# Modulated attention block followed by six windowed-attention and gated feed-forward layers

A Trainium2 kernel in raw Bass, and a series of changes to it. Each change is traced through the code, then its result is given.

The kernel first loads `X`, builds the modulation rows `mod`, and forms a layer-normalised projection in chunks whose query and key results are split into three bfloat16 parts and stored in DRAM. A full attention over 16 heads of width 8 follows, then a loop over `NT` = 8 token tiles that projects the attention output, saves the residual in `x_mid` and writes the normalised tile back to `X`. `layers` then runs 48 pipelined steps (six layers of eight tiles) of windowed attention and a feed-forward part, with `Ring` handing out four PSUM slots and recording the last reader of each. The last section loads `x_mid` again and adds it to the gated `X`. Every engine has its own instruction stream, and order between them comes from counting semaphores wrapped in `Count`, with `all_engine_barrier` between sections.

## The inputs

The reference program's inputs, by name, type and shape:

~~~text
L0_attn_X: float32 [4, 1024, 128]
L0_attn_Wq: float32 [128, 128]
L0_attn_bq: float32 [128]
L0_attn_Wk: float32 [128, 128]
L0_attn_bk: float32 [128]
L0_attn_Wv: float32 [128, 128]
L0_attn_bv: float32 [128]
L0_attn_Wo: float32 [128, 128]
L0_attn_bo: float32 [128]
L0_ffn_Wqkv: float32 [6, 128, 3072]
L0_ffn_q_scale: float32 [6, 64]
L0_ffn_k_scale: float32 [6, 64]
L0_ffn_Wo: float32 [6, 1024, 128]
L0_ffn_ln_g: float32 [6, 128]
L0_ffn_ln_b: float32 [6, 128]
L0_ffn_W1: float32 [6, 128, 682]
L0_ffn_b1: float32 [6, 682]
L0_ffn_W2: float32 [6, 341, 128]
L0_ffn_b2: float32 [6, 128]
L0_c: float32 [4, 128]
L0_wmod: float32 [128, 768]
~~~

## The kernel

This version passes the check below. Parts that the changes do not touch are left out, as marked.

~~~python
from contextlib import ExitStack
import numpy as np
import concourse.bass as bass
from concourse import mybir
F32 = mybir.dt.float32
BF16 = mybir.dt.bfloat16
F32R = mybir.dt.float32r
ALU = mybir.AluOpType
ACT = mybir.ActivationFunctionType
AX = mybir.AxisListType
P = 128
B, S, D = 4, 1024, 128
NT = S // P
H, DH = 16, 8
NL = 6
LH, LD = 16, 64
INNER = LH * LD
WIN = 32
FF = int(D * 4 * 2 / 3)
LN_EPS = 1e-5
MASKED = -1e30
QB = 64
KB = QB + WIN
CH = [(c * P, min(P, FF - c * P)) for c in range((FF + P - 1) // P)]
NPART = 3
NPROD = NPART * NPART * DH
MROW = 96
KROWS = MROW + 2
GH = 4
NG = B * H // GH
VW = 32
class Count:
    def __init__(self, sem, per=1):
        self.sem, self.per = sem, per
    def at(self, n, k=None):
        k = self.per if k is None else k
        if isinstance(n, tuple):
            base, off = n
            return base * self.per + (self.per * off + k)
        return self.per * n + k
    def wait(self, engine, n, k=None):
        engine.wait_ge(self.sem, self.at(n, k))
def build(nc, ins, out):
    pe, act, dve, pool, sp = nc.tensor, nc.scalar, nc.vector, nc.gpsimd, nc.sync
    whole = ExitStack()
    def sb(ctx, name, shape, dt=F32):
        return ctx.enter_context(nc.sbuf_tensor(name, shape, dt))
    def ps(ctx, name, shape, dt=F32):
        return ctx.enter_context(nc.psum_tensor(name, shape, dt))
    def count(ctx, name, per=1):
        return Count(ctx.enter_context(nc.semaphore(name)), per)
    X = sb(whole, "X", [P, B, NT, D])
    ident = sb(whole, "ident", [P, P])
    ident_b = sb(whole, "ident_b", [P, P], BF16)
    ones = sb(whole, "ones", [P, P])
    gate_b = sb(whole, "gate_b", [P, B, D])
    spare = sb(whole, "spare", [P, 1])
    x_mid = nc.dram_tensor("x_mid", [P, B, NT, D], F32, kind="Internal").ap()
    parts_d = [nc.dram_tensor(f"parts_{n}", [B, NPART, P, S], BF16, kind="Internal").ap() for n in "qk"]
    x_dram = ins["X"].rearrange("b (t p) c -> p b t c", p=P)
    out_dram = out.rearrange("b (t p) c -> p b t c", p=P)
    first = ExitStack()
    mod = sb(first, "mod", [P, 6, B, D])
    VA = sb(first, "VA", [P, B, NT, H, DH + 1])
    AO = sb(first, "AO", [P, B, NT, D])
    woT = sb(first, "woT", [P, D])
    rows = sb(first, "rows", [1, 2, D])
    with ExitStack() as c:
        cT = sb(c, "cT", [P, B])
        wmod = sb(c, "wmod", [P, 6 * D])
        sig = sb(c, "sig", [P, 3, B])
        modT = sb(c, "modT", [P, 6, B])
        tmp = sb(c, "tmp", [P, 2, 2, B])
        diag = sb(c, "diag", [P, 6, B, D])
        p_mod = ps(c, "p_mod", [P, 6, B])
        p_bc = ps(c, "p_bc", [P, 6, B, D])
        s_in = count(c, "s_in", 16)
        s_cst = count(c, "s_cst")
# ... lines 79 to 83 left out
        s_mc = count(c, "s_mc")
        for dst, src in ((cT[:, :], ins["cT"]), (wmod[:, :], ins["wmod"]), (X[:, :, :, :], x_dram),
                         (woT[:, :], ins["woT"]), (rows[:, 0, :], ins["bv"]), (rows[:, 1, :], ins["bo"])):
            sp.dma_start(dst, src).then_inc(s_in.sem, 16)
        pool.memset(ident[:, :], 0.0).then_inc(s_cst.sem, 1)
        pool.memset(ones[:, :], 1.0).then_inc(s_cst.sem, 1)
        pool.memset(VA[:, :, :, :, DH:DH + 1], 1.0).then_inc(s_cst.sem, 1)
        pool.wait_ge(s_cst.sem, 3)
        pool.affine_select(out=ident[:, :], in_=ident[:, :], compare_op=ALU.not_equal, fill=1.0,
                           base=0, pattern=[[-1, P]], channel_multiplier=1).then_inc(s_cst.sem, 1)
        act.wait_ge(s_in.sem, 16 * 6)
        act.activation(sig[:, 0, :], cT[:, :], ACT.Exp, scale=-1.0).then_inc(s_e.sem, 1)
        n_v = 0
        def step(ins_):
            nonlocal n_v
            n_v += 1
            ins_.then_inc(s_v.sem, 1)
            dve.wait_ge(s_v.sem, n_v)
        dve.wait_ge(s_cst.sem, 4)
        step(dve.tensor_copy(ident_b[:, :], ident[:, :]))
        dve.wait_ge(s_e.sem, 1)
        step(dve.tensor_scalar_add(sig[:, 1, :], sig[:, 0, :], 1.0))
# ... lines 106 to 122 left out
        for j in range(6):
# ... lines 124 to 126 left out
            s_dg.wait(pe, j)
            pe.matmul(p_bc[:, j, :, :], ones[:, :], diag[:, j, :, :], start=True, stop=True).then_inc(s_bc.sem, 1)
            s_bc.wait(act, j)
            act.activation(mod[:, j, :, :], p_bc[:, j, :, :], ACT.Copy).then_inc(s_mc.sem, 1)
# ... lines 131 to 133 left out
    CT = 4
    NC = B * NT // CT
    with ExitStack() as c:
# ... lines 137 to 168 left out
        act.wait_ge(s_w.sem, 16 * 5)
        def layernorm(n, b, u, fresh):
            for j in range(CT):
                i = dve.bn_stats(stats[:, u, j, :], X[:, b, CT * u + j, :])
            i.then_inc(s_ln.sem, 1)
            s_ln.wait(dve, n, 1)
            dve.memset(spare[:, :], 0.0)
            for j in range(CT):
                i = dve.bn_aggr(mv[:, u, j, :], stats[:, u, j, :])
            i.then_inc(s_ln.sem, 1)
            s_ln.wait(dve, n, 2)
            dve.tensor_scalar_add(mv[:, u, :, 1:2], mv[:, u, :, 1:2], LN_EPS).then_inc(s_ln.sem, 1)
            s_ln.wait(pool, n, 3)
            pool.tensor_tensor(out=rstd[:, u, :], in0=mv[:, u, :, 1], in1=power[:, :], op=ALU.pow)\
                .then_inc(s_rs.sem, 1)
            s_rs.wait(dve, n)
            if not fresh:
                s_t.wait(dve, (n[0], n[1] - 2))
            for j in range(CT):
                i = dve.tensor_scalar(hn[:, u, j, :], X[:, b, CT * u + j, :], mv[:, u, j, 0:1],
                                      rstd[:, u, j:j + 1], ALU.subtract, ALU.mult)
            i.then_inc(s_ln.sem, 1)
            for m, op in ((1, ALU.mult), (0, ALU.add)):
                s_ln.wait(dve, n, 5 - m)
                dve.tensor_tensor(out=hn[:, u, :, :], in0=hn[:, u, :, :],
                                  in1=mod[:, m, b, :].unsqueeze(1).broadcast_to([P, CT, D]),
                                  op=op).then_inc(s_ln.sem, 1)
        def chunk(n, b, u, fresh):
            layernorm(n, b, u, fresh)
            s_ln.wait(pe, n, 6)
            if not fresh:
                s_hT.wait(pe, (n[0], n[1] - 2))
            for j in range(CT):
                mm = pe.transpose(p_t[:, u, j * P:(j + 1) * P], hn[:, u, j, :], ident[:, :])
            mm.then_inc(s_t.sem, 1)
            s_t.wait(act, n)
            if not fresh:
                s_vp.wait(act, (n[0], n[1] - 2))
            act.activation(hT[:, u, :], p_t[:, u, :], ACT.Copy).then_inc(s_hT.sem, 1)
            s_hT.wait(pe, n)
            for i in range(2):
                if not fresh:
                    s_full.wait(pe, (n[0], n[1] - 2), i + 1)
                pe.matmul(p_qk[:, u, i, :], wT[i][:, :], hT[:, u, :], start=True, stop=True).then_inc(s_qk.sem, 1)
            if not fresh:
                s_va.wait(pe, (n[0], n[1] - 2))
            for j in range(CT):
                pe.matmul(p_v[:, u, j, :], hT[:, u, j * P:(j + 1) * P], wT[2][:, :], start=True, stop=False)
                mm = pe.matmul(p_v[:, u, j, :], ones[0:1, :], rows[:, 0, :], start=False, stop=True)
            mm.then_inc(s_vp.sem, 1)
            for i in range(2):
                s_qk.wait(act, n, i + 1)
                if not fresh:
                    s_sp.wait(act, (n[0], n[1] - 2))
                act.activation(full[:, u, i, :], p_qk[:, u, i, :], ACT.Identity,
                               bias=bias[:, i:i + 1]).then_inc(s_full.sem, 1)
            s_vp.wait(act, n)
            act.activation(VA[:, b, CT * u:CT * u + CT, :, 0:DH],
                           p_v[:, u, :, :].rearrange("p t (h d) -> p t h d", d=DH),
                           ACT.Copy).then_inc(s_va.sem, 1)
            for i in range(2):
                s_full.wait(dve, n, i + 1)
                if not fresh:
                    s_pd[u][i].wait(dve, (b, -1))
                k = 5 * i
                dve.tensor_copy(parts[:, u, i, 0, :], full[:, u, i, :]).then_inc(s_sp.sem, 1)
                s_sp.wait(dve, n, k + 1)
                dve.tensor_tensor(out=rest[:, i, :], in0=full[:, u, i, :], in1=parts[:, u, i, 0, :],
                                  op=ALU.subtract).then_inc(s_sp.sem, 1)
                s_sp.wait(dve, n, k + 2)
                dve.tensor_copy(parts[:, u, i, 1, :], rest[:, i, :]).then_inc(s_sp.sem, 1)
                s_sp.wait(dve, n, k + 3)
                dve.tensor_tensor(out=parts[:, u, i, 2, :], in0=rest[:, i, :], in1=parts[:, u, i, 1, :],
                                  op=ALU.subtract).then_inc(s_sp.sem, 2)
                s_sp.wait(sp, n, k + 5)
                sp.dma_start(parts_d[i][b, :, :, u * CT * P:(u + 1) * CT * P].rearrange("j p n -> p j n"),
                             parts[:, u, i, :, :]).then_inc(s_pd[u][i].sem, 16)
        for u in range(2):
            chunk(u, 0, u, True)
        with nc.Fori(1, B) as b:
            for u in range(2):
                chunk((b * 2, u), b, u, False)
        for u in range(2):
            for i in range(2):
                s_pd[u][i].wait(sp, B - 1)
        nc.all_engine_barrier()
    with ExitStack() as c:
        QA = sb(c, "QA", [KROWS, 2, 2, GH, 512], BF16)
        KA = sb(c, "KA", [KROWS, 2, GH, S], BF16)
        VG = sb(c, "VG", [P, 2, NT, GH, VW])
        E = sb(c, "E", [P, 4, GH, 512])
        negmax = sb(c, "negmax", [P, 2, GH, 4])
        nm = sb(c, "nm", [GH * 4, 2, P])
        nmb = sb(c, "nmb", [GH * 4, 2, 2, P], BF16)
        OE = sb(c, "OE", [P, 2, 512])
        rsum = sb(c, "rsum", [P, 2, 4, GH])
        p_max = ps(c, "p_max", [P, 2, S])
        p_s = ps(c, "p_s", [P, 2, 512])
        p_o = ps(c, "p_o", [P, 2, 512])
        HU = 16
        s_z = count(c, "s_z")
        s_ld = count(c, "s_ld", 16 * 3 * NPART * NPART)
        s_vg = count(c, "s_vg")
        s_mx = count(c, "s_mx", 2 * HU + 2)
        s_mr = count(c, "s_mr", 2 * HU + 2)
        s_mb = count(c, "s_mb", 4)
        s_md = count(c, "s_md", 64)
        s_st = count(c, "s_st", 64)
        s_ex = count(c, "s_ex", 64)
        s_pv = count(c, "s_pv", 16)
        s_oe = count(c, "s_oe", 2)
        s_ot = count(c, "s_ot", 2)
        s_rc = count(c, "s_rc", 2)
        s_ao = count(c, "s_ao", 2)
        pool.memset(QA[:, :, :, :, :], 0.0).then_inc(s_z.sem, 1)
        pool.memset(VG[:, :, :, :, :], 0.0).then_inc(s_z.sem, 1)
        dve.memset(KA[:, :, :, :], 0.0).then_inc(s_z.sem, 1)
        dve.wait_ge(s_z.sem, 3)
        dve.memset(KA[MROW:KROWS, :, :, :], 1.0).then_inc(s_z.sem, 1)
        sp.wait_ge(s_z.sem, 4)
        pool.wait_ge(s_z.sem, 4)
        pe.wait_ge(s_z.sem, 4)
        def add(n, d):
            return (n[0], n[1] + d) if isinstance(n, tuple) else n + d
        def heads(hg):
            return slice(hg * GH, hg * GH + GH) if isinstance(hg, int) else bass.ds(hg * GH, GH)
        def load(n, b, hg, p, reuse):
            if reuse:
                s_st.wait(sp, add(n, -2))
            for i in range(NPART):
                for j in range(NPART):
# ... lines 300 to 302 left out
                    for qh in range(2):
                        sp.dma_start(QA[r:r + DH, p, qh, :, :], q[:, heads(hg), qh * 512:(qh + 1) * 512])\
                            .then_inc(s_ld.sem, 16)
                    sp.dma_start(KA[r:r + DH, p, :, :], k[:, heads(hg), :]).then_inc(s_ld.sem, 16)
        def values(n, b, hg, p, reuse):
            if reuse:
                s_pv.wait(pool, add(n, -2))
            pool.tensor_copy(VG[:, p, :, :, 0:DH + 1], VA[:, b, :, heads(hg), :]).then_inc(s_vg.sem, 1)
        unit_log = {}
        def max_unit(n, p, qh, i, reuse, halves=(0, 1)):
            k = qh * (HU + 1) + i
            c_, qt = divmod(i, 4)
            if 0 in halves and (reuse or k >= 2):
                s_mr.wait(pe, n if k >= 2 else add(n, -1), k - 1 if k >= 2 else 2 * HU + 2 + k - 1)
            if i == 0 and qh == 0:
                s_ld.wait(pe, n)
# ... lines 319 to 328 left out
        def max_rows(n, p, qh, reuse):
# ... lines 330 to 332 left out
            pe.transpose(p_max[0:GH * 4, slot, 0:P], negmax[:, qh, :, :].rearrange("p c q -> p (c q)"),
                         ident[:, :]).then_inc(s_mx.sem, 1)
            s_mx.wait(dve, n, k + 1)
            dve.tensor_copy(nm[:, qh, :], p_max[0:GH * 4, slot, 0:P]).then_inc(s_mr.sem, 1)
            s_mr.wait(dve, n, k + 1)
            if reuse:
                s_md.wait(dve, add(n, -1), 32 * (qh + 1))
            dve.tensor_copy(nmb[:, qh, 0, :], nm[:, qh, :]).then_inc(s_mb.sem, 1)
            s_mb.wait(dve, n, 2 * qh + 1)
# ... lines 342 to 347 left out
        def score(n, p, s, c_, reuse):
# ... lines 349 to 352 left out
            elif reuse:
                s_ex.wait(pe, add(n, -1), 64 + i - 1)
            if kb == 0 and c_ == 0:
                s_md.wait(pe, n, 32 * (qh + 1))
# ... lines 357 to 359 left out
            if c_ == 0 and (s >= 4 or reuse):
                s_pv.wait(act, n if s >= 4 else add(n, -1), s - 3 if s >= 4 else s + 13)
            act.activation(E[:, s % 4, c_, :], p_s[:, i % 2, :], ACT.Exp, scale=DH ** -0.5)\
                .then_inc(s_ex.sem, 1)
        def weigh(n, p, s, reuse, halves=(0, 1)):
# ... lines 365 to 374 left out
            if kb == 0 and reuse:
                s_ao.wait(pe, add(n, -1), qh + 1)
            for c_ in range(GH):
                mm = pe.matmul(p_o[c_ * VW:(c_ + 1) * VW, qh, lo:hi], VG[:, p, kb, c_, :], E[:, s % 4, c_, lo:hi],
# ... lines 379 to 381 left out
        def result_copy(n, qh, reuse):
            s_pv.wait(dve, n, 8 * (qh + 1))
            if reuse:
                s_ot.wait(dve, add(n, -1), qh + 1)
            dve.tensor_copy(OE[:, qh, :], p_o[:, qh, :]).then_inc(s_oe.sem, 1)
        def result(n, b, hg, qh, reuse):
# ... lines 388 to 445 left out
        HG = H // GH
# ... lines 447 to 462 left out
    with ExitStack() as c:
# ... lines 464 to 469 left out
        rstd = sb(c, "rstd2", [P, B])
        p_t = ps(c, "p_t2", [P, B, P])
        p_w = ps(c, "p_w2", [P, B, D])
        s_pw = count(c, "s_pw2")
        s_c = count(c, "s_c")
        s_t = count(c, "s_t2")
        s_tc = count(c, "s_tc")
        s_w = count(c, "s_w2")
        s_d = count(c, "s_d", 8)
        s_r = count(c, "s_r2")
        s_xm = count(c, "s_xm", 16)
        pool.memset(power[:, :], -0.5).then_inc(s_pw.sem, 1)
        pool.wait_ge(s_pw.sem, 1)
        with nc.Fori(0, NT) as t:
            n = (t, 0)
            dve.tensor_scalar_mul(ao[:, :, :], AO[:, :, t, :], 1.0).then_inc(s_c.sem, 1)
            s_c.wait(pe, n)
            for b in range(B):
                mm = pe.transpose(p_t[:, b, :], ao[:, b, :], ident[:, :])
            mm.then_inc(s_t.sem, 1)
            s_t.wait(act, n)
            act.activation(aoT[:, :, :], p_t[:, :, :], ACT.Copy).then_inc(s_tc.sem, 1)
            s_tc.wait(pe, n)
            for b in range(B):
                pe.matmul(p_w[:, b, :], aoT[:, b, :], woT[:, :], start=True, stop=False)
                mm = pe.matmul(p_w[:, b, :], ones[0:1, :], rows[:, 1, :], start=False, stop=True)
            mm.then_inc(s_w.sem, 1)
            s_w.wait(dve, n)
            dve.tensor_tensor(out=gated[:, :, :], in0=p_w[:, :, :], in1=mod[:, 2, :, :], op=ALU.mult)\
                .then_inc(s_d.sem, 1)
            s_d.wait(dve, n, 1)
            dve.tensor_tensor(out=gated[:, :, :], in0=gated[:, :, :], in1=X[:, :, t, :], op=ALU.add)\
                .then_inc(s_d.sem, 1)
            s_d.wait(dve, n, 2)
            sp.wait_ge(s_d.sem, s_d.at(n, 2))
            sp.dma_start(x_mid[:, :, t, :], gated[:, :, :]).then_inc(s_xm.sem, 16)
            for b in range(B):
                i = dve.bn_stats(stats[:, b, :], gated[:, b, :])
            i.then_inc(s_d.sem, 1)
            s_d.wait(dve, n, 3)
            dve.memset(spare[:, :], 0.0)
            for b in range(B):
                i = dve.bn_aggr(mv[:, b, :], stats[:, b, :])
            i.then_inc(s_d.sem, 1)
            s_d.wait(dve, n, 4)
            dve.tensor_scalar_add(mv[:, :, 1:2], mv[:, :, 1:2], LN_EPS).then_inc(s_d.sem, 1)
            s_d.wait(pool, n, 5)
            pool.tensor_tensor(out=rstd[:, :], in0=mv[:, :, 1], in1=power[:, :], op=ALU.pow)\
                .then_inc(s_r.sem, 1)
            s_r.wait(dve, n)
            for b in range(B):
                i = dve.tensor_scalar(X[:, b, t, :], gated[:, b, :], mv[:, b, 0:1], rstd[:, b:b + 1],
                                      ALU.subtract, ALU.mult)
            i.then_inc(s_d.sem, 1)
            s_d.wait(dve, n, 6)
            dve.tensor_tensor(out=X[:, :, t, :], in0=X[:, :, t, :], in1=mod[:, 4, :, :], op=ALU.mult)\
                .then_inc(s_d.sem, 1)
            s_d.wait(dve, n, 7)
            s_xm.wait(dve, n)
            dve.tensor_tensor(out=X[:, :, t, :], in0=X[:, :, t, :], in1=mod[:, 3, :, :], op=ALU.add)\
                .then_inc(s_d.sem, 1)
            s_d.wait(dve, n, 8)
        nc.all_engine_barrier()
    first.close()
    layers(nc, ins, X, ident, ident_b, ones, spare, sb, ps, count)
    with ExitStack() as c:
        XM = sb(c, "XM", [P, B, NT, D])
        s_l = count(c, "s_l", 16)
        s_f = count(c, "s_f", 2)
        s_out = count(c, "s_out", 16)
        for b in range(B):
            sp.dma_start(XM[:, b, :, :], x_mid[:, b, :, :]).then_inc(s_l.sem, 16)
        for b in range(B):
            dve.tensor_tensor(out=X[:, b, :, :], in0=X[:, b, :, :],
                              in1=gate_b[:, b, :].unsqueeze(1).broadcast_to([P, NT, D]),
                              op=ALU.mult).then_inc(s_f.sem, 1)
            dve.wait_ge(s_f.sem, 2 * b + 1)
            dve.wait_ge(s_l.sem, 16 * B)
            dve.tensor_tensor(out=X[:, b, :, :], in0=X[:, b, :, :], in1=XM[:, b, :, :],
                              op=ALU.add).then_inc(s_f.sem, 1)
            s_f.wait(sp, b)
            sp.dma_start(out_dram[:, b, :, :], X[:, b, :, :]).then_inc(s_out.sem, 16)
        sp.wait_ge(s_out.sem, 16 * B)
    whole.close()
def layers(nc, ins, X, ident, ident_b, ones, spare, sb, ps, count):
    pe, act, dve, pool, sp = nc.tensor, nc.scalar, nc.vector, nc.gpsimd, nc.sync
    c = ExitStack()
    Wqkv = sb(c, "Wqkv", [P, 2, 2, 3 * INNER], F32R)
    share = 3 * INNER // NT
    Wraw = sb(c, "Wraw", [P, share])
    Wo = sb(c, "Wo", [P, 2, LH // 2, D])
    qks = sb(c, "qks", [P, 2, 2, 2, LD])
    W1 = sb(c, "W1", [P, 2 * FF])
    W2 = sb(c, "W2", [P, len(CH), D])
    b1 = sb(c, "b1", [P, 2, len(CH)])
    b2 = sb(c, "b2", [1, D])
    ln = sb(c, "ln", [P, 2])
    rope = sb(c, "rope", [P, NT, 2, 2, LD])
    tab = sb(c, "tab", [P, 2, 2, LD])
    mask = sb(c, "mask", [P, 2, 4 * KB], BF16)
    power = sb(c, "power3", [P, 2 * LH])
    begun = sb(c, "begun", [P, NT])
    xin = sb(c, "xin", [P, B, D])
    XS = sb(c, "XS", [P, B, 2, WIN + P + 1], F32R)
    QK = sb(c, "QK", [P, 2 * INNER])
    SQ = sb(c, "SQ", [P, 2 * INNER])
# ... lines 576 to 582 left out
    E = sb(c, "Ew", [P, 2, LH, KB])
    mx = sb(c, "mx", [P, 2, LH])
    sm = sb(c, "sm", [P, 2, 2, LH])
    V = sb(c, "V", [KB, 2, INNER])
    ET = sb(c, "ET", [KB, LH, P])
    OT = sb(c, "OT", [P, LH // 2, P])
    x1 = sb(c, "x1", [P, B, D])
    FS = sb(c, "FS", [P, B, P + 1])
# ... lines 591 to 595 left out
    G = sb(c, "G", [P, 2, B * P])
    HH = sb(c, "HH", [P, len(CH), B * P])
    NR = 4
    R = ps(c, "R", [P, NR, 512])
    PS = ps(c, "PS", [P, 4, 512])
# ... lines 601 to 611 left out
    def load_attention(l, par):
        hf = LD // 2
        for dst, src in (
            (qks[:, par, 0, 0, :], ins["q_scale"][l].partition_broadcast(P)),
            (qks[:, par, 0, 1, :], ins["k_scale"][l].partition_broadcast(P)),
            (qks[:, par, 1, :, 0:hf], ins["qk_scale"][l, :, hf:LD].partition_broadcast(P)),
            (qks[:, par, 1, :, hf:LD], ins["qk_scale"][l, :, 0:hf].partition_broadcast(P)),
            (Wo[:, par, 0:4, :], ins["Wo"][l, 0:4 * P].rearrange("(a p) n -> p a n", p=P)),
            (Wo[:, par, 4:8, :], ins["Wo"][l, 4 * P:8 * P].rearrange("(a p) n -> p a n", p=P)),
        ):
            sp.dma_start(dst, src).then_inc(s_wa.sem, 16)
    def load_ff(l):
        for dst, src in (
            (W1[:, :], ins["W1"][l]),
            (W2[:, 0:2, :], ins["W2"][l, 0:2 * P].rearrange("(a p) n -> p a n", p=P)),
            (W2[0:FF - 2 * P, 2, :], ins["W2"][l, 2 * P:FF]),
            *((b1[0:w, :, i], ins["b1"][l].rearrange("(i f) -> f i", i=2)[lo:lo + w]) for i, (lo, w) in enumerate(CH)),
            (b2[:, :], ins["b2"][l].unsqueeze(0)),
            (ln[:, 0:1], ins["ln_g"][l].unsqueeze(1)),
            (ln[:, 1:2], ins["ln_b"][l].unsqueeze(1)),
        ):
            with nc.allow_non_contiguous_dma("small columns"):
                sp.dma_start(dst, src).then_inc(s_wf.sem, 16)
    class At:
        def __init__(self, u, first=False):
            self.u, self.first = u, first
            self.tile = u * B
            self.t, self.t_prev, self.t_next = u % NT, (u + NT - 1) % NT, (u + 1) % NT
            self.layer, self.par = u // NT, u // NT % 2
            self.par_prev = ((u + NT - 1) // NT + 1) % 2
        def time(self, d):
            return self.t if d >= 0 else self.t_prev
        def later(self, d):
            return (self.time(d) + NT - 1) // NT
        def before(self, d):
            return (self.u + NT + d) % NT
        def parity(self, d):
            return self.par if d >= 0 else self.par_prev
    waited = {}
    def wait_once(e, name, base, d, k):
        k = s[name].per if k is None else k
        if waited.get((e.engine, name), (-99, 0)) >= (d, k):
            return
        waited[e.engine, name] = (d, k)
        s[name].wait(e, (base, d), k)
    def wait(e, name, at, d, k=None):
        if not (at.first and d < 0):
            wait_once(e, name, at.tile, d, k)
    def waitf(e, name, at, k=None, d=-1):
        wait_once(e, name, at.u, d, k)
    def inc(i, name, n=1):
        return i.then_inc(s[name].sem, n)
    class Ring:
        def __init__(self):
            self.n, self.last = 0, [None] * NR
        def take(self, at):
            r = self.n % NR
            self.n += 1
            if self.last[r]:
                kind, name, d, k = self.last[r]
                if kind == "tile":
                    wait(pe, name, at, d, k)
                else:
                    waitf(pe, name, at, k, d)
            self.last[r] = None
            return r
        def read(self, r, name, d, k, kind="tile"):
            self.last[r] = (kind, name, d, k)
        def next_step(self):
            self.last = [x and (x[0], x[1], x[2] - (B if x[0] == "tile" else 1), x[3]) for x in self.last]
    ring = Ring()
    hc = D // 2
    def read_input(at, t, prev):
        if prev is not None:
            wait(dve, "xT", at, prev)
        inc(dve.tensor_scalar_mul(xin[:, :, :], X[:, :, t, :], 1.0), "xi")
    def rotary_table(at):
        wait(dve, "t2", at, -1)
        inc(dve.tensor_tensor(out=tab[:, :, :, :], in0=rope[:, at.t, :, :, :], in1=qks[:, at.par, :, :, :],
                              op=ALU.mult), "tab")
    def halo_x(at, d, t):
        b = d % B
        wait(dve, "vp", at, d - B)
        wait(dve, "xl", at, d - B)
        inc(dve.tensor_scalar(XS[:, b, :, 0:WIN + 1], XS[:, b, :, P:P + WIN + 1].bitcast(F32), begun[:, bass.ds(t, 1)], None,
                              ALU.mult), "hal")
    def input_T(at, d):
        b = d % B
        r = ring.take(at)
        waitf(pe, "xi", at, d=d // B)
        inc(pe.transpose(R[:, r, 0:P], xin[:, b, :], ident[:, :]), "xT")
        wait(act, "hal", at, d)
        wait(act, "xT", at, d)
        shifted = ((slice(0, hc), WIN), (slice(hc, D), WIN + 1))
        for c_, o in shifted:
            inc(act.activation(XS[c_, b, 0, o:o + P], R[c_, r, 0:P], ACT.Copy), "xs")
        wait(dve, "xs", at, d)
        for c_, o in shifted:
            inc(dve.tensor_tensor(out=XS[c_, b, 1, o:o + P], in0=R[c_, r, 0:P],
                                  in1=XS[c_, b, 0, o:o + P].bitcast(F32), op=ALU.subtract), "xl")
        ring.read(r, "xl", d, 2)
    def project(at, d, rows, bank, tokens, cols):
        for n, (i, j) in enumerate(((0, 0), (0, 1), (1, 0))):
            mm = pe.matmul(R[0:rows, bank, :], XS[:, d % B, i, tokens:tokens + rows],
                           Wqkv[:, at.parity(d), j, cols:cols + 512], start=(n == 0), stop=(n == 2))
        return mm
    def split_next(at):
        cols = bass.ds(at.t * share, share)
        part = [Wqkv[:, (at.layer + 1) % 2, j, cols] for j in range(2)]
        s_wr.wait(dve, (at.u, 0))
        inc(dve.tensor_scalar_mul(part[0], Wraw[:, :], 1.0), "wsp")
        waitf(dve, "wsp", at, 1, 0)
        inc(dve.tensor_tensor(out=part[1], in0=Wraw[:, :], in1=part[0].bitcast(F32), op=ALU.subtract), "wsp")
# ... lines 725 to 736 left out
    def view_qk(a):
        return a.rearrange("p (i h e) -> p i h e", i=2, e=LD)
    def square(at, d):
        wait(act, "qke", at, d)
        wait(act, "ss", at, d - 1, 1)
        inc(act.activation(SQ[:, :], QK[:, :], ACT.Square), "sq")
    def rotate_cos(at, d):
        wait(dve, "qke", at, d)
        wait(dve, "tq", at, d - 2)
        waitf(dve, "tab", at, d=0)
        inc(dve.tensor_tensor(out=view_qk(T1[:, d % 2, :]), in0=view_qk(QK[:, :]),
                              in1=tab[:, 0].unsqueeze(2).broadcast_to([P, 2, LH, LD]), op=ALU.mult), "t1")
# ... lines 749 to 759 left out
    def norms(at, d):
        p = d % 2
        wait(dve, "sq", at, d)
        inc(dve.reduce_sum(ss[:, p, :], SQ[:, :].rearrange("p (h e) -> p h e", e=LD), axis=AX.X), "ss")
        wait(dve, "ss", at, d, 1)
        inc(dve.tensor_scalar_max(ss[:, p, :], ss[:, p, :], 1e-24), "ss")
        wait(pool, "ss", at, d, 2)
        inc(pool.tensor_tensor(out=rn[:, p, :], in0=ss[:, p, :], in1=power[:, :], op=ALU.pow), "pw")
    def normalise(at, d):
        p = d % 2
        wait(dve, "ad", at, d)
        wait(dve, "pw", at, d)
        t1 = T1[:, p, :].rearrange("p (h e) -> p h e", e=LD)
        inc(dve.tensor_tensor(out=t1, in0=t1, in1=rn[:, p, :].unsqueeze(2).broadcast_to([P, 2 * LH, LD]),
                              op=ALU.mult), "no")
    def halo_k(at, d):
        b = d % B
        wait(dve, "s", at, d - 1)
        wait(dve, "te", at, d - B)
        inc(dve.tensor_scalar(kT[:, :, 0:WIN], kH[:, b, :, :], begun[:, bass.ds(at.time(d), 1)], None,
                              ALU.mult), "kh")
# ... lines 781 to 799 left out
    def scores(at, d, hf):
        b, p = d % B, d % 2
        wait(pe, "te", at, d)
        wait(pe, "kh", at, d)
        wait(pe, "sub", at, d - 1, hf + 1)
        for par in range(2):
            bank, o = 2 * hf + par, par * LD
            pe.matmul(PS[:, bank, 0:4 * KB], ident_b[:, :], mask[:, at.later(d), :], start=True, stop=False,
                      skip_group_check=True)
            for g in range(2):
                for j in range(4):
                    pair = 4 * hf + j
                    mm = pe.matmul(PS[g * QB:(g + 1) * QB, bank, j * KB:(j + 1) * KB],
                                   qT[o:o + LD, pair, g * QB:(g + 1) * QB],
                                   kT[o:o + LD, pair, g * QB:g * QB + KB],
                                   start=False, stop=True, skip_group_check=True)
        inc(mm, "s")
        view = PS[:, 2 * hf:2 * hf + 2, 0:4 * KB].rearrange("p a (j k) -> p a j k", k=KB)
        m = mx[:, p, 8 * hf:8 * hf + 8].rearrange("p (a j) -> p a j", a=2)
        e = E[:, p, 8 * hf:8 * hf + 8, :].rearrange("p (a j) k -> p a j k", a=2)
        wait(dve, "s", at, d, hf + 1)
        inc(dve.reduce_max(m, view, axis=AX.X), "mx")
        wait(dve, "mx", at, d, hf + 1)
        if hf == 0:
            wait(dve, "pt", at, d - 2)
        inc(dve.tensor_tensor(out=e, in0=view, in1=m.unsqueeze(3).broadcast_to([P, 2, 4, KB]),
                              op=ALU.subtract), "sub")
    def exponentials(at, d, hf):
        wait(act, "sub", at, d, hf + 1)
        e = E[:, d % 2, 8 * hf:8 * hf + 8, :]
        inc(act.activation(e, e, ACT.Exp), "ex")
# ... lines 831 to 861 left out
    def attend(at, d):
        wait(pe, "ve", at, d)
        for hf in range(2):
# ... lines 865 to 878 left out
            ring.read(r, "oe", d, hf + 1)
    def output(at, d):
        b = d % B
        r = ring.take(at)
        for pair in range(LH // 2):
            wait(pe, "oe", at, d, pair // 4 + 1)
            mm = pe.matmul(R[:, r, 0:D], OT[:, pair, :], Wo[:, at.parity(d), pair, :], start=(pair == 0),
                           stop=(pair == LH // 2 - 1))
        inc(mm, "wo")
        wait(dve, "wo", at, d)
        t = at.time(d)
        inc(dve.tensor_tensor(out=x1[:, b, :], in0=R[:, r, 0:D], in1=X[:, b, t, :], op=ALU.add), "x1")
        ring.read(r, "x1", d, 1)
        wait(dve, "x1", at, d, 1)
        inc(dve.tensor_scalar_mul(X[:, b, t, :], x1[:, b, :], 1.0), "x1")
    def ff_carry(at, d):
        if type(at.u) is not int or at.u + d > 0:
            waitf(dve, "f2", at, None, d - 1)
            waitf(dve, "f1e", at, None, d - 1)
        inc(dve.tensor_scalar(FS[hc:D, :, 0:1], FS[hc:D, :, P:P + 1], begun[hc:D, bass.ds(at.before(d), 1)], None,
                              ALU.mult), "fc")
    def ff_shift(at, d):
        r = ring.take(at)
        wait(pe, "x1", at, B * d + B - 1, 2)
        for b in range(B):
            mm = pe.transpose(R[:, r, b * P:(b + 1) * P], x1[:, b, :], ident[:, :])
        inc(mm, "f1")
        waitf(act, "fc", at, None, d)
        waitf(act, "f1", at, None, d)
        src = R[:, r, :].rearrange("p (b n) -> p b n", b=B)
        inc(act.activation(FS[0:hc, :, 0:P], src[0:hc], ACT.Copy), "f1e")
        inc(act.activation(FS[hc:D, :, 1:P + 1], src[hc:D], ACT.Copy), "f1e")
        ring.read(r, "f1e", d, 2, "step")
    def ff_stats(at, d):
        waitf(pe, "f1e", at, None, d)
        waitf(pe, "fc", at, None, d)
        r = ring.take(at)
        for b in range(B):
            mm = pe.transpose(R[:, r, b * P:(b + 1) * P], FS[:, b, 0:P], ident[:, :])
        inc(mm, "f2")
        waitf(dve, "f2", at, None, d)
        inc(dve.tensor_copy(fx[:, :, :], R[:, r, :].rearrange("p (b n) -> p b n", b=B)), "f2e")
        ring.read(r, "f2e", d, 1, "step")
        waitf(dve, "f2e", at, None, d)
        for b in range(B):
            i = dve.bn_stats(fst[:, b, :], fx[:, b, :])
        inc(i, "fst")
        waitf(dve, "fst", at, 1, d)
        dve.memset(spare[:, :], 0.0)
        for b in range(B):
            i = dve.bn_aggr(fmv[:, b, :], fst[:, b, :])
        inc(i, "fst")
        waitf(dve, "fst", at, 2, d)
        inc(dve.tensor_scalar_add(fmv[:, :, 1:2], fmv[:, :, 1:2], LN_EPS), "fst")
        waitf(pool, "fst", at, 3, d)
        inc(pool.tensor_tensor(out=frs[:, :], in0=fmv[:, :, 1], in1=power[:, 0:B], op=ALU.pow), "frs")
    def ff_scale(at, d):
        waitf(dve, "frs", at, None, d)
        for b in range(B):
            i = dve.tensor_scalar(fx[:, b, :], fx[:, b, :], fmv[:, b, 0:1], frs[:, b:b + 1],
                                  ALU.subtract, ALU.mult)
        inc(i, "fn")
    def ff_norm(at, d):
        for e in (pe, act, dve):
            if isinstance(at.u, int):
                s_wf.wait(e, (at.u + d) // NT)
            else:
                s_wf.wait(e, ((at.u + (NT + d)) // NT, -1))
        waitf(pe, "fn", at, None, d)
        r = ring.take(at)
# ... lines 949 to 953 left out
        ring.read(r, "f3e", d, 1, "step")
    def ff_up(at, d):
        waitf(pe, "f3e", at, None, d)
        for i, (lo, w) in enumerate(CH):
# ... lines 958 to 967 left out
            waitf(dve, "g", at, i + 1, d)
            inc(dve.scalar_tensor_tensor(HH[0:w, i, :], R[0:w, ra, :], b1[0:w, 0, i:i + 1], G[0:w, i % 2, :],
                                         ALU.add, ALU.mult), "hh")
            ring.read(ra, "hh", d, i + 1, "step")
    def ff_down(at, d):
        waitf(pe, "hh", at, None, d)
        r = ring.take(at)
        for b in range(B):
            for i, (lo, w) in enumerate(CH):
                pe.matmul(R[:, r, b * P:(b + 1) * P], HH[0:w, i, b * P:(b + 1) * P], W2[0:w, i, :],
                          start=(i == 0), stop=False)
            mm = pe.matmul(R[:, r, b * P:(b + 1) * P], ones[0:1, :], b2[:, :], start=False, stop=True)
        inc(mm, "f5")
        waitf(dve, "f5", at, None, d)
        xt = X[:, :, at.before(d), :]
        inc(dve.tensor_tensor(out=xt, in0=xt, in1=R[:, r, :].rearrange("p (b n) -> p b n", b=B),
                              op=ALU.add), "fx")
        ring.read(r, "fx", d, 1, "step")
        ring.n += 2
    def step(at, new=True, slots=B, ff=2):
        waited.clear()
        for d in range(slots):
            mid = (d >= 2 or not at.first) and (new or d < 2)
            after = (d >= 1 or not at.first) and (new or d < 1)
            old = (d >= 3 or not at.first) and (new or d < 3)
            def feed_forward(slot, part, before, banks=1):
                if d == slot:
                    if ff >= before:
                        part(at, -before)
                    else:
                        ring.n += banks
            if new and d == B - 1:
                read_input(at, at.t_next, d)
            if old:
                project_v(at, d - 3)
            else:
                ring.n += 4
            feed_forward(3, ff_shift, 1)
            feed_forward(0, ff_norm, 2)
            feed_forward(1, ff_up, 2, 6)
            if mid:
                scores(at, d - 2, 0)
            feed_forward(3, ff_stats, 1)
            if mid:
                scores(at, d - 2, 1)
                exponentials(at, d - 2, 0)
            if after:
                normalise(at, d - 1)
            if new and d == 0:
                for e in (pe, dve):
                    s_wa.wait(e, (at.layer, 0))
                if not at.first:
                    waitf(pe, "wsp", at, None, -1)
            if new:
                project_qk(at, d, (0, 1))
            else:
# ... lines 1024 to 1045 left out
            if new:
                rotate_sin(at, d)
                square(at, d)
            feed_forward(3, ff_scale, 1, 0)
            if old:
                attend(at, d - 3)
            else:
                ring.n += 2
            if after:
                transpose_qk(at, d - 1)
            else:
                ring.n += 4
            if new:
                halo_x(at, d + 1, at.t if d < B - 1 else at.t_next)
                input_T(at, d + 1)
            else:
                ring.n += 1
            if old:
                output(at, d - 3)
            else:
                ring.n += 1
            feed_forward(2, ff_carry, 1, 0)
            if new:
                norms(at, d)
            if new and d == B - 1:
                split_next(at)
        ring.next_step()
    sp.dma_start(rope[:, :, :, :, :], ins["rope"]).then_inc(s_c.sem, 16)
    sp.dma_start(mask[:, :, :], ins["mask"]).then_inc(s_c.sem, 16)
    first_w = T1[:, :, :].rearrange("p a n -> p (a n)")[:, 0:3 * INNER]
    sp.dma_start(first_w, ins["Wqkv"][0]).then_inc(s_w0.sem, 16)
    load_attention(0, 0)
    load_ff(0)
    pool.memset(power[:, :], -0.5).then_inc(s_one.sem, 1)
    pool.memset(kH[:, :, :, :], 0.0).then_inc(s_one.sem, 1)
    pool.memset(FS[:, :, :], 0.0).then_inc(s_one.sem, 1)
    pool.memset(begun[:, 0:1], 0.0).then_inc(s_one.sem, 1)
    pool.memset(begun[:, 1:NT], 1.0).then_inc(s_one.sem, 1)
    dve.wait_ge(s_one.sem, 5)
    for j in range(2):
        dve.tensor_scalar_mul(XS[:, :, j, P:P + WIN + 1], FS[:, :, 0:WIN + 1], 1.0).then_inc(s_one.sem, 1)
    for e in (pool, dve, act, pe):
        e.wait_ge(s_one.sem, 7)
    for e in (pe, dve):
        s_c.wait(e, 0)
    steps = NL * NT
    read_input(At(0, True), 0, None)
    s_w0.wait(dve, 0, 16)
    dve.tensor_scalar_mul(Wqkv[:, 0, 0, :], first_w, 1.0).then_inc(s_w0.sem, 1)
# ... lines 1095 to 1099 left out
    halo_x(At(0, True), 0, 0)
    input_T(At(0, True), 0)
    step(At(0, True), ff=0)
    step(At(1), ff=1)
    start = (ring.n % NR, list(ring.last))
    with nc.Fori(2, steps, engines=[e.engine for e in (pe, act, dve, pool)]) as u:
        step(At(u))
        assert start == (ring.n % NR, ring.last), (start, ring.n % NR, ring.last)
    end = At(steps)
    step(end, new=False, slots=3)
    ring.last = [x and (x[0], x[1], x[2] + (B if x[0] == "tile" else 1), x[3]) for x in ring.last]
    for part in (ff_shift, ff_stats, ff_scale, ff_norm, ff_up, ff_down):
        part(end, -1)
    def reload_ff(l):
        wait_at = (l * NT, -1)
        if isinstance(l, int):
            sp.wait_ge(s["f5"].sem, s["f5"].at(l * NT - 1))
        else:
            s["f5"].wait(sp, wait_at)
        load_ff(l)
    def load_share(l, t, following):
        u = l * NT + t
        if isinstance(u, int):
            if u > 0:
                s["wsp"].wait(sp, u - 1)
        else:
            s["wsp"].wait(sp, (u, -1))
        cols = slice(t * share, (t + 1) * share) if isinstance(t, int) else bass.ds(t * share, share)
        sp.dma_start(Wraw[:, :], ins["Wqkv"][following][:, cols]).then_inc(s_wr.sem, 16)
    def reload(l, following):
        load_share(l, 0, following)
        if isinstance(l, int):
            if l > 0:
                sp.wait_ge(s["wo"].sem, s["wo"].at(l * NT * B - 1))
        else:
            s["wo"].wait(sp, (l * (NT * B), -1))
        s_wa.wait(sp, (l, 0))
        if not (isinstance(l, int) and l == last):
# ... lines 1138 to 1147 left out
    reload(last, 0)
    s_wr.wait(sp, NL * NT - 1)
    nc.all_engine_barrier()
    c.close()
# ... lines 1152 to 1178 left out
def kernel(**inputs):
# ... lines 1180 to 1195 left out
    ins = {k: nc.dram_tensor(f"in_{k}", v.shape, mybir.dt.from_np(v.dtype), kind="ExternalInput").ap()
           for k, v in arrays.items()}
    out = nc.dram_tensor("out", (B, S, D), F32, kind="ExternalOutput").ap()
# ... lines 1199 to 1202 left out
~~~

## The check

Each version is built for the chip and then run in the instruction-level simulator with its race detector on. The run must end, and the outputs must be finite and agree with the reference within bounds. A version can fail by a data race (a PSUM bank conflict among them), a semaphore race, a deadlock, NaN or inf, wrong values, a read of memory that it has not written, or a refusal by the build. The simulator fills memory that was never written with NaN and refuses most reads of bytes that still belong to an earlier tile.

## Change 1, to the kernel above

This one passes the check and is taken as given; a later change starts from it.

~~~diff
--- before.py
+++ after.py
@@ -501,7 +501,7 @@
             dve.tensor_tensor(out=gated[:, :, :], in0=gated[:, :, :], in1=X[:, :, t, :], op=ALU.add)\
                 .then_inc(s_d.sem, 1)
             s_d.wait(dve, n, 2)
-            sp.wait_ge(s_d.sem, s_d.at(n, 2))
+            s_d.wait(sp, n, 2)
             sp.dma_start(x_mid[:, :, t, :], gated[:, :, :]).then_inc(s_xm.sem, 16)
             for b in range(B):
                 i = dve.bn_stats(stats[:, b, :], gated[:, b, :])
~~~

## Change 2, on top of change 1

~~~diff
--- before.py
+++ after.py
@@ -193,8 +193,7 @@
                 dve.tensor_tensor(out=hn[:, u, :, :], in0=hn[:, u, :, :],
                                   in1=mod[:, m, b, :].unsqueeze(1).broadcast_to([P, CT, D]),
                                   op=op).then_inc(s_ln.sem, 1)
-        def chunk(n, b, u, fresh):
-            layernorm(n, b, u, fresh)
+        def chunk(n, b, u, fresh, more=True):
             s_ln.wait(pe, n, 6)
             if not fresh:
                 s_hT.wait(pe, (n[0], n[1] - 2))
@@ -226,6 +225,8 @@
             act.activation(VA[:, b, CT * u:CT * u + CT, :, 0:DH],
                            p_v[:, u, :, :].rearrange("p t (h d) -> p t h d", d=DH),
                            ACT.Copy).then_inc(s_va.sem, 1)
+            if more:
+                layernorm((n[0], n[1] + 1), b + u, 1 - u, fresh and u == 0)
             for i in range(2):
                 s_full.wait(dve, n, i + 1)
                 if not fresh:
@@ -243,11 +244,14 @@
                 s_sp.wait(sp, n, k + 5)
                 sp.dma_start(parts_d[i][b, :, :, u * CT * P:(u + 1) * CT * P].rearrange("j p n -> p j n"),
                              parts[:, u, i, :, :]).then_inc(s_pd[u][i].sem, 16)
+        layernorm((0, 0), 0, 0, True)
         for u in range(2):
-            chunk(u, 0, u, True)
-        with nc.Fori(1, B) as b:
+            chunk((0, u), 0, u, True)
+        with nc.Fori(1, B - 1) as b:
             for u in range(2):
                 chunk((b * 2, u), b, u, False)
+        for u in range(2):
+            chunk((2 * (B - 1), u), B - 1, u, False, more=(u == 0))
         for u in range(2):
             for i in range(2):
                 s_pd[u][i].wait(sp, B - 1)
@@ -480,9 +484,11 @@
         s_xm = count(c, "s_xm", 16)
         pool.memset(power[:, :], -0.5).then_inc(s_pw.sem, 1)
         pool.wait_ge(s_pw.sem, 1)
-        with nc.Fori(0, NT) as t:
-            n = (t, 0)
+        def add(n, d):
+            return (n[0], n[1] + d) if isinstance(n, tuple) else n + d
+        def fetch(n, t):
             dve.tensor_scalar_mul(ao[:, :, :], AO[:, :, t, :], 1.0).then_inc(s_c.sem, 1)
+        def product(n):
             s_c.wait(pe, n)
             for b in range(B):
                 mm = pe.transpose(p_t[:, b, :], ao[:, b, :], ident[:, :])
@@ -494,9 +500,14 @@
                 pe.matmul(p_w[:, b, :], aoT[:, b, :], woT[:, :], start=True, stop=False)
                 mm = pe.matmul(p_w[:, b, :], ones[0:1, :], rows[:, 1, :], start=False, stop=True)
             mm.then_inc(s_w.sem, 1)
+        def residual(n, t, more):
             s_w.wait(dve, n)
             dve.tensor_tensor(out=gated[:, :, :], in0=p_w[:, :, :], in1=mod[:, 2, :, :], op=ALU.mult)\
                 .then_inc(s_d.sem, 1)
+            if more:
+                fetch(add(n, 1), t + 1)
+                s_d.wait(pe, n, 1)
+                product(add(n, 1))
             s_d.wait(dve, n, 1)
             dve.tensor_tensor(out=gated[:, :, :], in0=gated[:, :, :], in1=X[:, :, t, :], op=ALU.add)\
                 .then_inc(s_d.sem, 1)
@@ -529,6 +540,11 @@
             dve.tensor_tensor(out=X[:, :, t, :], in0=X[:, :, t, :], in1=mod[:, 3, :, :], op=ALU.add)\
                 .then_inc(s_d.sem, 1)
             s_d.wait(dve, n, 8)
+        fetch(0, 0)
+        product(0)
+        with nc.Fori(0, NT - 1) as t:
+            residual((t, 0), t, True)
+        residual(NT - 1, NT - 1, False)
         nc.all_engine_barrier()
     first.close()
     layers(nc, ins, X, ident, ident_b, ones, spare, sb, ps, count)
@@ -909,7 +925,7 @@
         inc(act.activation(FS[0:hc, :, 0:P], src[0:hc], ACT.Copy), "f1e")
         inc(act.activation(FS[hc:D, :, 1:P + 1], src[hc:D], ACT.Copy), "f1e")
         ring.read(r, "f1e", d, 2, "step")
-    def ff_stats(at, d):
+    def ff_tokens(at, d):
         waitf(pe, "f1e", at, None, d)
         waitf(pe, "fc", at, None, d)
         r = ring.take(at)
@@ -919,6 +935,7 @@
         waitf(dve, "f2", at, None, d)
         inc(dve.tensor_copy(fx[:, :, :], R[:, r, :].rearrange("p (b n) -> p b n", b=B)), "f2e")
         ring.read(r, "f2e", d, 1, "step")
+    def ff_stats(at, d):
         waitf(dve, "f2e", at, None, d)
         for b in range(B):
             i = dve.bn_stats(fst[:, b, :], fx[:, b, :])
@@ -1007,10 +1024,11 @@
             feed_forward(1, ff_up, 2, 6)
             if mid:
                 scores(at, d - 2, 0)
-            feed_forward(3, ff_stats, 1)
+            feed_forward(3, ff_tokens, 1)
             if mid:
                 scores(at, d - 2, 1)
                 exponentials(at, d - 2, 0)
+            feed_forward(3, ff_stats, 1, 0)
             if after:
                 normalise(at, d - 1)
             if new and d == 0:
@@ -1057,11 +1075,12 @@
                 ring.n += 4
             if new:
                 halo_x(at, d + 1, at.t if d < B - 1 else at.t_next)
-                input_T(at, d + 1)
+            if old:
+                output(at, d - 3)
             else:
                 ring.n += 1
-            if old:
-                output(at, d - 3)
+            if new:
+                input_T(at, d + 1)
             else:
                 ring.n += 1
             feed_forward(2, ff_carry, 1, 0)
@@ -1108,7 +1127,7 @@
     end = At(steps)
     step(end, new=False, slots=3)
     ring.last = [x and (x[0], x[1], x[2] + (B if x[0] == "tile" else 1), x[3]) for x in ring.last]
-    for part in (ff_shift, ff_stats, ff_scale, ff_norm, ff_up, ff_down):
+    for part in (ff_shift, ff_tokens, ff_stats, ff_scale, ff_norm, ff_up, ff_down):
         part(end, -1)
     def reload_ff(l):
         wait_at = (l * NT, -1)
~~~

The change software-pipelines `layernorm` and the output projection one step ahead, splits `ff_tokens` from `ff_stats`, and issues `output` before `input_T`. Two things are to be checked: whether the early `layernorm` and `product` overwrite `hn`, `aoT` and `p_w` only after their last readers, and whether every `ring.take` still waits for its slot's last reader while the ring position agrees across steps.

`layernorm` for chunk n rewrites `hn[:, u, ...]` behind `s_t.wait(dve, (n[0], n[1] - 2))`, a threshold of n - 1 that counts the transposes of chunk n - 2, the previous readers of that half. Calls number 1 + 2 + 4 + 1 = 8 for eight chunks. In the projection, `fetch` follows `s_w.wait(dve, n)`, so the transposes of `ao` are done. `s_d.wait(pe, n, 1)`, threshold 8t + 1, holds the next `product` until `gated` has taken `p_w`. ACT rewrites `aoT` after the new transposes signal `s_t`; matmuls complete in program order (the Trainium skill, "TensorE: Matmul & The Clock Gate"), so the old readers of `aoT` have finished.

`ff_tokens` keeps the one `ring.take`; `ff_stats` has none and is given 0 banks. `output` and `input_T` each take one slot or add 1, so the swap keeps the total, and `take` waits for whatever `ring.read` recorded, `"x1"` or `"xl"`. The pair makes the last two ring uses of slot 3 in step 1 and in every loop step, so the assertion on `start` agrees. The closing list calls `ff_tokens` before `ff_stats`, supplying the last `f2e`.

Verdict: it passes the check.

Result: the version passed the check.

## Change 3, on top of change 2

~~~diff
--- before.py
+++ after.py
@@ -22,6 +22,7 @@
 QB = 64
 KB = QB + WIN
 CH = [(c * P, min(P, FF - c * P)) for c in range((FF + P - 1) // P)]
+LASTW = CH[-1][1]
 NPART = 3
 NPROD = NPART * NPART * DH
 MROW = 96
@@ -65,6 +66,10 @@
     AO = sb(first, "AO", [P, B, NT, D])
     woT = sb(first, "woT", [P, D])
     rows = sb(first, "rows", [1, 2, D])
+    QA = sb(first, "QA", [KROWS, 2, 2, GH, 512], BF16)
+    KA = sb(first, "KA", [KROWS, 2, GH, S], BF16)
+    VG = sb(first, "VG", [P, 2, NT, GH, VW])
+    s_z = count(first, "s_z")
     with ExitStack() as c:
         cT = sb(c, "cT", [P, B])
         wmod = sb(c, "wmod", [P, 6 * D])
@@ -91,6 +96,11 @@
         pool.wait_ge(s_cst.sem, 3)
         pool.affine_select(out=ident[:, :], in_=ident[:, :], compare_op=ALU.not_equal, fill=1.0,
                            base=0, pattern=[[-1, P]], channel_multiplier=1).then_inc(s_cst.sem, 1)
+        pool.memset(QA[:, :, :, :, :], 0.0).then_inc(s_z.sem, 1)
+        pool.memset(VG[:, :, :, :, :], 0.0).then_inc(s_z.sem, 1)
+        pool.memset(KA[0:MROW, :, :, :], 0.0).then_inc(s_z.sem, 1)
+        pool.wait_ge(s_z.sem, 3)
+        pool.memset(KA[MROW:KROWS, :, :, :], 1.0).then_inc(s_z.sem, 1)
         act.wait_ge(s_in.sem, 16 * 6)
         act.activation(sig[:, 0, :], cT[:, :], ACT.Exp, scale=-1.0).then_inc(s_e.sem, 1)
         n_v = 0
@@ -257,9 +267,6 @@
                 s_pd[u][i].wait(sp, B - 1)
         nc.all_engine_barrier()
     with ExitStack() as c:
-        QA = sb(c, "QA", [KROWS, 2, 2, GH, 512], BF16)
-        KA = sb(c, "KA", [KROWS, 2, GH, S], BF16)
-        VG = sb(c, "VG", [P, 2, NT, GH, VW])
         E = sb(c, "E", [P, 4, GH, 512])
         negmax = sb(c, "negmax", [P, 2, GH, 4])
         nm = sb(c, "nm", [GH * 4, 2, P])
@@ -270,7 +277,6 @@
         p_s = ps(c, "p_s", [P, 2, 512])
         p_o = ps(c, "p_o", [P, 2, 512])
         HU = 16
-        s_z = count(c, "s_z")
         s_ld = count(c, "s_ld", 16 * 3 * NPART * NPART)
         s_vg = count(c, "s_vg")
         s_mx = count(c, "s_mx", 2 * HU + 2)
@@ -284,11 +290,6 @@
         s_ot = count(c, "s_ot", 2)
         s_rc = count(c, "s_rc", 2)
         s_ao = count(c, "s_ao", 2)
-        pool.memset(QA[:, :, :, :, :], 0.0).then_inc(s_z.sem, 1)
-        pool.memset(VG[:, :, :, :, :], 0.0).then_inc(s_z.sem, 1)
-        dve.memset(KA[:, :, :, :], 0.0).then_inc(s_z.sem, 1)
-        dve.wait_ge(s_z.sem, 3)
-        dve.memset(KA[MROW:KROWS, :, :, :], 1.0).then_inc(s_z.sem, 1)
         sp.wait_ge(s_z.sem, 4)
         pool.wait_ge(s_z.sem, 4)
         pe.wait_ge(s_z.sem, 4)
@@ -578,7 +579,6 @@
     W1 = sb(c, "W1", [P, 2 * FF])
     W2 = sb(c, "W2", [P, len(CH), D])
     b1 = sb(c, "b1", [P, 2, len(CH)])
-    b2 = sb(c, "b2", [1, D])
     ln = sb(c, "ln", [P, 2])
     rope = sb(c, "rope", [P, NT, 2, 2, LD])
     tab = sb(c, "tab", [P, 2, 2, LD])
@@ -642,7 +642,7 @@
             (W2[:, 0:2, :], ins["W2"][l, 0:2 * P].rearrange("(a p) n -> p a n", p=P)),
             (W2[0:FF - 2 * P, 2, :], ins["W2"][l, 2 * P:FF]),
             *((b1[0:w, :, i], ins["b1"][l].rearrange("(i f) -> f i", i=2)[lo:lo + w]) for i, (lo, w) in enumerate(CH)),
-            (b2[:, :], ins["b2"][l].unsqueeze(0)),
+            (W2[LASTW:LASTW + 1, len(CH) - 1, :], ins["b2"][l].unsqueeze(0)),
             (ln[:, 0:1], ins["ln_g"][l].unsqueeze(1)),
             (ln[:, 1:2], ins["ln_b"][l].unsqueeze(1)),
         ):
@@ -991,9 +991,9 @@
         r = ring.take(at)
         for b in range(B):
             for i, (lo, w) in enumerate(CH):
-                pe.matmul(R[:, r, b * P:(b + 1) * P], HH[0:w, i, b * P:(b + 1) * P], W2[0:w, i, :],
-                          start=(i == 0), stop=False)
-            mm = pe.matmul(R[:, r, b * P:(b + 1) * P], ones[0:1, :], b2[:, :], start=False, stop=True)
+                w += (i == len(CH) - 1)
+                mm = pe.matmul(R[:, r, b * P:(b + 1) * P], HH[0:w, i, b * P:(b + 1) * P], W2[0:w, i, :],
+                               start=(i == 0), stop=(i == len(CH) - 1))
         inc(mm, "f5")
         waitf(dve, "f5", at, None, d)
         xt = X[:, :, at.before(d), :]
~~~

`QA`, `KA` and `VG` are allocated and filled during setup, and the `b2` bias becomes row `LASTW` of the last `W2` chunk, replacing its separate matmul. Two things are to be checked: whether the setup memsets counted by `s_z` finish before `QA`, `KA` and `VG` are used, and whether row `LASTW` of the last `HH` chunk holds 1.0 whenever `ff_down` reads it.

Pool fills `QA`, `VG` and `KA[0:MROW, :, :, :]` with one `s_z` increment each, waits for 3, and fills `KA[MROW:KROWS, :, :, :]` as the fourth. SP, Pool and PE each stop at `wait_ge(s_z.sem, 4)` in the attention section before they use these buffers, and `first` stays open until the output projection is over. This place holds.

`FF` is int(341.33) = 341, so `CH` ends in (256, 85) and `LASTW` is 85. In `ff_down`, `w += (i == len(CH) - 1)` makes the last contraction 86 rows: `HH[0:86, 2, ...]` against `W2[0:86, 2, :]`. `load_ff` puts `b2` into row 85 of `W2`. `ff_up` still stores `HH[0:w, i, :]` with w = 85, which is rows 0 to 84.

The five startup fills counted by `s_one` go to `power`, `kH`, `FS` and `begun`, and the diff adds no writer of `HH`. `waitf(pe, "hh", at, None, d)` counts only the stores of `ff_up`. The first `ff_down` therefore reads row 85 of `HH` unwritten; on a chip, leftover bytes would scale the bias.

Verdict: it reads memory that it has not written, or goes out of bounds.

Result: the version read memory that it had not written, or went out of bounds.

~~~text
RuntimeError: Attempt to read data for sbuf tensor HH (id: 90) accessed memory that's partially uninitialized
~~~

## Change 4, on top of change 2

~~~diff
--- before.py
+++ after.py
@@ -22,6 +22,7 @@
 QB = 64
 KB = QB + WIN
 CH = [(c * P, min(P, FF - c * P)) for c in range((FF + P - 1) // P)]
+LASTW = CH[-1][1]
 NPART = 3
 NPROD = NPART * NPART * DH
 MROW = 96
@@ -65,6 +66,10 @@
     AO = sb(first, "AO", [P, B, NT, D])
     woT = sb(first, "woT", [P, D])
     rows = sb(first, "rows", [1, 2, D])
+    QA = sb(first, "QA", [KROWS, 2, 2, GH, 512], BF16)
+    KA = sb(first, "KA", [KROWS, 2, GH, S], BF16)
+    VG = sb(first, "VG", [P, 2, NT, GH, VW])
+    s_z = count(first, "s_z")
     with ExitStack() as c:
         cT = sb(c, "cT", [P, B])
         wmod = sb(c, "wmod", [P, 6 * D])
@@ -91,6 +96,10 @@
         pool.wait_ge(s_cst.sem, 3)
         pool.affine_select(out=ident[:, :], in_=ident[:, :], compare_op=ALU.not_equal, fill=1.0,
                            base=0, pattern=[[-1, P]], channel_multiplier=1).then_inc(s_cst.sem, 1)
+        pool.memset(QA[:, :, :, :, :], 0.0).then_inc(s_z.sem, 1)
+        pool.memset(VG[:, :, :, :, :], 0.0).then_inc(s_z.sem, 1)
+        pool.memset(KA[0:MROW, :, :, :], 0.0).then_inc(s_z.sem, 1)
+        pool.memset(KA[MROW:KROWS, :, :, :], 1.0).then_inc(s_z.sem, 1)
         act.wait_ge(s_in.sem, 16 * 6)
         act.activation(sig[:, 0, :], cT[:, :], ACT.Exp, scale=-1.0).then_inc(s_e.sem, 1)
         n_v = 0
@@ -257,9 +266,6 @@
                 s_pd[u][i].wait(sp, B - 1)
         nc.all_engine_barrier()
     with ExitStack() as c:
-        QA = sb(c, "QA", [KROWS, 2, 2, GH, 512], BF16)
-        KA = sb(c, "KA", [KROWS, 2, GH, S], BF16)
-        VG = sb(c, "VG", [P, 2, NT, GH, VW])
         E = sb(c, "E", [P, 4, GH, 512])
         negmax = sb(c, "negmax", [P, 2, GH, 4])
         nm = sb(c, "nm", [GH * 4, 2, P])
@@ -270,7 +276,6 @@
         p_s = ps(c, "p_s", [P, 2, 512])
         p_o = ps(c, "p_o", [P, 2, 512])
         HU = 16
-        s_z = count(c, "s_z")
         s_ld = count(c, "s_ld", 16 * 3 * NPART * NPART)
         s_vg = count(c, "s_vg")
         s_mx = count(c, "s_mx", 2 * HU + 2)
@@ -284,11 +289,6 @@
         s_ot = count(c, "s_ot", 2)
         s_rc = count(c, "s_rc", 2)
         s_ao = count(c, "s_ao", 2)
-        pool.memset(QA[:, :, :, :, :], 0.0).then_inc(s_z.sem, 1)
-        pool.memset(VG[:, :, :, :, :], 0.0).then_inc(s_z.sem, 1)
-        dve.memset(KA[:, :, :, :], 0.0).then_inc(s_z.sem, 1)
-        dve.wait_ge(s_z.sem, 3)
-        dve.memset(KA[MROW:KROWS, :, :, :], 1.0).then_inc(s_z.sem, 1)
         sp.wait_ge(s_z.sem, 4)
         pool.wait_ge(s_z.sem, 4)
         pe.wait_ge(s_z.sem, 4)
@@ -578,7 +578,6 @@
     W1 = sb(c, "W1", [P, 2 * FF])
     W2 = sb(c, "W2", [P, len(CH), D])
     b1 = sb(c, "b1", [P, 2, len(CH)])
-    b2 = sb(c, "b2", [1, D])
     ln = sb(c, "ln", [P, 2])
     rope = sb(c, "rope", [P, NT, 2, 2, LD])
     tab = sb(c, "tab", [P, 2, 2, LD])
@@ -642,7 +641,7 @@
             (W2[:, 0:2, :], ins["W2"][l, 0:2 * P].rearrange("(a p) n -> p a n", p=P)),
             (W2[0:FF - 2 * P, 2, :], ins["W2"][l, 2 * P:FF]),
             *((b1[0:w, :, i], ins["b1"][l].rearrange("(i f) -> f i", i=2)[lo:lo + w]) for i, (lo, w) in enumerate(CH)),
-            (b2[:, :], ins["b2"][l].unsqueeze(0)),
+            (W2[LASTW:LASTW + 1, len(CH) - 1, :], ins["b2"][l].unsqueeze(0)),
             (ln[:, 0:1], ins["ln_g"][l].unsqueeze(1)),
             (ln[:, 1:2], ins["ln_b"][l].unsqueeze(1)),
         ):
@@ -991,9 +990,9 @@
         r = ring.take(at)
         for b in range(B):
             for i, (lo, w) in enumerate(CH):
-                pe.matmul(R[:, r, b * P:(b + 1) * P], HH[0:w, i, b * P:(b + 1) * P], W2[0:w, i, :],
-                          start=(i == 0), stop=False)
-            mm = pe.matmul(R[:, r, b * P:(b + 1) * P], ones[0:1, :], b2[:, :], start=False, stop=True)
+                w += (i == len(CH) - 1)
+                mm = pe.matmul(R[:, r, b * P:(b + 1) * P], HH[0:w, i, b * P:(b + 1) * P], W2[0:w, i, :],
+                               start=(i == 0), stop=(i == len(CH) - 1))
         inc(mm, "f5")
         waitf(dve, "f5", at, None, d)
         xt = X[:, :, at.before(d), :]
@@ -1099,12 +1098,14 @@
     pool.memset(kH[:, :, :, :], 0.0).then_inc(s_one.sem, 1)
     pool.memset(FS[:, :, :], 0.0).then_inc(s_one.sem, 1)
     pool.memset(begun[:, 0:1], 0.0).then_inc(s_one.sem, 1)
+    lo = LASTW // 32 * 32
+    pool.memset(HH[lo:lo + 32, len(CH) - 1, :], 1.0).then_inc(s_one.sem, 1)
     pool.memset(begun[:, 1:NT], 1.0).then_inc(s_one.sem, 1)
-    dve.wait_ge(s_one.sem, 5)
+    dve.wait_ge(s_one.sem, 6)
     for j in range(2):
         dve.tensor_scalar_mul(XS[:, :, j, P:P + WIN + 1], FS[:, :, 0:WIN + 1], 1.0).then_inc(s_one.sem, 1)
     for e in (pool, dve, act, pe):
-        e.wait_ge(s_one.sem, 7)
+        e.wait_ge(s_one.sem, 8)
     for e in (pe, dve):
         s_c.wait(e, 0)
     steps = NL * NT
~~~

`QA`, `KA` and `VG` are filled during setup by four unseparated Pool memsets, and `b2` moves into a `W2` row multiplied by a row of ones set in `HH`. Two things are to be checked: whether the two `KA` memsets touch disjoint partitions, and whether the `HH` memset covers row `LASTW` and is ordered by `s_one` before `ff_up` writes the rows it shares.

`KA[0:MROW, ...]` covers partitions 0 to 95 and `KA[MROW:KROWS, ...]` covers 96 and 97, so these two are disjoint. The `VG` fill between `QA` and `KA`, however, spans all 128. Pool cores take sixteen partitions each, counted from an instruction's start: core 6 writes 96 to 111 of `VG`, while the ones fill, starting at 96, falls to core 0.

The Trainium skill's "GPSIMD Engine Reference" states that a core begins the next instruction when its own share is done and that nothing synchronises the cores except what an instruction's own implementation does. The last Pool wait, `pool.wait_ge(s_cst.sem, 3)`, stands before all four fills. Core 0 can finish its shares and write partitions 96 and 97 while core 6 is still filling `VG` there. The bytes differ, but two cores write one partition group unordered, which is the race.

`lo` is 85 // 32 * 32 = 64, so the `HH` fill includes row 85, and six fills plus two Vector copies make the awaited 8 before `ff_up`. That fill, starting at 64 among fills starting at 0, repeats the fault, but setup runs first.

Verdict: it fails with a data race.

Result: the version failed with a data race.

~~~text
RaceCondition: Serialization hazard (Pool instruction with Q7 core 6 writing SBUF partitions 96-111 then Pool instruction with Q7 core 0 writing SBUF partitions 96-111): the earlier instruction is Pool instruction #11 and engine Pool is only synchronized with Pool instructions through #7 when the current instruction issues; two Q7 cores both reading, or both writing, the same 16 SBUF partitions at the same time can corrupt data and hang the Pool engine (seen on trn2 hardware). Make the Pool engine wait for the earlier instruction's completion before it issues the current one.
Earlier instruction:
I-63 :  PL Memset out=[dt.float32@VG_set:[[2048, 128], [1, 2048]]] mode=Const constant=0  update:S[s_z]++1
Current instruction:
I-65 :  PL Memset out=[dt.bfloat16@KA_set+786432:[[8192, 2], [1, 8192]]] mode=Const constant=16256  update:S[s_z]++1
~~~
